# A change to a kernel

A Trainium2 kernel in raw Bass for eight cores. Each change is traced through the code before it is run; then its result is given, and at the end why.

## The inputs

From the reference program:

~~~python
kernel_name = 'mk_hybrid_d1_jaxref_r8_d144c7'
~~~

The reference program's inputs, by name, type and shape, before any split over the cores:

~~~text
L0_attn_a_x: float32 [4, 1024, 128]
L0_attn_a_ln1_w: float32 [128]
L0_attn_a_ln1_b: float32 [128]
L0_attn_a_ln2_w: float32 [128]
L0_attn_a_ln2_b: float32 [128]
L0_attn_a_time_decay: float32 [128]
L0_attn_a_time_first: float32 [128]
L0_attn_a_tmk: float32 [128]
L0_attn_a_tmv: float32 [128]
L0_attn_a_tmr: float32 [128]
L0_attn_a_att_kw: float32 [128, 128]
L0_attn_a_att_vw: float32 [128, 128]
L0_attn_a_att_rw: float32 [128, 128]
L0_attn_a_att_ow: float32 [128, 128]
L0_attn_a_f_tmk: float32 [128]
L0_attn_a_f_tmr: float32 [128]
L0_attn_a_f_kw: float32 [512, 128]
L0_attn_a_f_rw: float32 [128, 128]
L0_attn_a_f_vw: float32 [128, 512]
L0_attn_b_Wq: float32 [128, 128]
L0_attn_b_bq: float32 [128]
L0_attn_b_Wk: float32 [128, 128]
L0_attn_b_bk: float32 [128]
L0_attn_b_Wv: float32 [128, 128]
L0_attn_b_bv: float32 [128]
L0_attn_b_Wo: float32 [128, 128]
L0_attn_b_bo: float32 [128]
L0_attn_b_gamma: float32 [128]
L0_attn_b_beta: float32 [128]
L0_attn_b_rel_bias: float32 [16, 32, 32]
L0_ffn_gate: float32 [128, 8]
L0_ffn_W1: float32 [8, 128, 256]
L0_ffn_b1: float32 [8, 256]
L0_ffn_W2: float32 [8, 256, 128]
L0_ffn_b2: float32 [8, 128]
~~~

## The kernel

This version passes the check below. Parts that the changes do not touch are left out, as marked.

~~~python
from contextlib import ExitStack
import numpy as np
import concourse.bass as bass
from concourse import mybir
F32 = mybir.dt.float32
BF16 = mybir.dt.bfloat16
F32R = mybir.dt.float32r
ALU = mybir.AluOpType
ACT = mybir.ActivationFunctionType
AX = mybir.AxisListType
P = 128
CORES = 8
# ... lines 13 to 18 left out
CH = 512
NB = T // P
FB = 4
E, HB = 8, 2
# ... lines 23 to 42 left out
HALVES = 2
HQ, HS = NOWN // HALVES, SLOTS // HALVES
# ... lines 45 to 70 left out
(LN1W, LN1B, LN2W, LN2B, DECAY, FIRST, TMK, TMV, TMR, FTMK, FTMR, GAM, BET, BO, BQ, BK,
 BV, C_EPS, C_EPS2, C_ONE) = range(20)
def build(nc, x, w, out):
    with ExitStack() as ctx:
# ... lines 75 to 93 left out
        XP = sb("XP", [P, T])
# ... lines 95 to 121 left out
        negw, mix1, bqs = small[:, 0:1], small[:, 1:6], small[:, 6:7]
# ... lines 123 to 152 left out
        def vec(i):
            return at_col["vecs"][:, i:i + 1]
# ... lines 155 to 166 left out
        class Norm:
# ... lines 168 to 190 left out
            def pe_centre(self, e, c):
# ... lines 192 to 197 left out
                if self.own_first:
                    ps, blocks = (t.rearrange("p (a two n) -> p a two n", two=2, n=P) for t in (self.cent_ps(c), self.src(c)))
                    for side in range(2):
                        for k, part in enumerate(("centre_even", "centre_odd")):
                            m = e.matmul(ps[:, :, side, :], at_col[part], blocks[:, :, (side + k) % 2, :], start=(k == 0),
# ... lines 203 to 216 left out
            def act_scale(self, e, c):
# ... lines 218 to 222 left out
                if self.twice:
                    ins = e.activation(logs[:, 0, :], self.var_ps(c), ACT.Ln, scale=1.0 + EPS, bias=vec(C_EPS2))
                else:
                    ins = e.activation(logs[:, 0, :], self.var_ps(c), ACT.Ln, bias=vec(C_EPS))
                if self.keep:
                    ins = e.activation(logs[:, 1, :], self.var_ps(c), ACT.Ln, bias=vec(C_EPS))
# ... lines 229 to 231 left out
            def dve(self, e, c):
# ... lines 233 to 239 left out
                ins = e.tensor_tensor(dst, self.cent_ps(c), factors[:, 0, :], ALU.mult)
                if self.keep:
                    ins = e.tensor_tensor(self.keep(c), self.cent_ps(c), factors[:, 1, :], ALU.mult)
                ins.then_inc(self.normed, 1)
            def act_affine(self, e, c):
                e.wait_ge(self.normed, self.base + c + 1)
                e.activation(self.dst(c), self.bufs[c % self.nb][3], ACT.Identity, scale=vec(self.affine[0]),
                             bias=vec(self.affine[1])).then_inc(self.affined, 1)
# ... lines 248 to 263 left out
        class TimeMix:
# ... lines 265 to 290 left out
            def dve_prepare(self, e):
# ... lines 292 to 295 left out
                e.tensor_scalar(mix1, at_col["vecs"][:, TMK:FTMR + 1], -1.0, 1.0, ALU.mult, ALU.add)\
# ... lines 297 to 300 left out
                for m in range(3):
                    e.tensor_scalar(self.WM[:, m, 0, :], kvr[:, m, :], vec(TMK + m), None, ALU.mult)
                    last = e.tensor_scalar(self.WM[:, m, 1, :], kvr[:, m, :], mix1[:, m:m + 1], None, ALU.mult)
                last.then_inc(self.weights, 1)
            def act_prepare(self, e):
                e.activation(small[:, 7:8], vec(DECAY), ACT.Exp).then_inc(self.decay, 1)
                e.wait_ge(self.decay, 1)
                e.activation(negw, small[:, 7:8], ACT.Copy, scale=-1.0).then_inc(self.decay, 1)
            def pe_kvr(self, e, c):
# ... lines 310 to 319 left out
                for m, ps in enumerate((self.k(c), self.v(c), self.r_ps)):
                    for half, src in enumerate((self.hi(H, c), self.lo(H, c))):
                        last = e.matmul(ps, self.WM[:, m, half, :], src, start=(half == 0), stop=(half == 1),
# ... lines 323 to 333 left out
            def dve_exponents(self, e, c):
                ea, u = self.EA[c % 2], vec(FIRST)
# ... lines 336 to 340 left out
                e.tensor_tensor_scan(self.hi(self.PPC, c), negw.to_broadcast([P, TC]), self.k(c),
                                     self.PPC[:, c * TC:c * TC + 1], ALU.add, ALU.max).then_inc(self.max, 1)
# ... lines 343 to 345 left out
                e.scalar_tensor_tensor(out=self.PM[c % 2], in0=self.k(c), scalar=u, in1=self.lo(self.PPC, c),
                                       op0=ALU.add, op1=ALU.max).then_inc(self.pm, 1)
                e.scalar_tensor_tensor(out=ea[:, 0, :], in0=self.lo(self.PPC, c), scalar=negw,
                                       in1=self.hi(self.PPC, c), op0=ALU.add, op1=ALU.subtract)
                e.tensor_tensor(ea[:, 1, :], self.k(c), self.hi(self.PPC, c), ALU.subtract)
                e.wait_ge(self.pm, c + 1)
                e.scalar_tensor_tensor(out=ea[:, 3, :], in0=self.k(c), scalar=u, in1=self.PM[c % 2],
                                       op0=ALU.add, op1=ALU.subtract).then_inc(self.expo, 1)
            def pool_exponent(self, e, c):
                e.wait_ge(self.pm, c + 1)
                e.tensor_tensor(self.EA[c % 2][:, 2, :], self.lo(self.PPC, c), self.PM[c % 2],
                                ALU.subtract).then_inc(self.expo_pool, 1)
# ... lines 358 to 361 left out
            def dve_scans(self, e, c):
                ex = self.EA[c % 2]
                e.wait_ge(self.exped, c + 1)
                e.tensor_tensor(self.EV[c % 2], ex[:, 1, :], self.v(c), ALU.mult).then_inc(self.ev, 1)
                if c:
                    e.wait_ge(self.bb, c)
                e.tensor_tensor_scan(self.hi(self.BBC, c), ex[:, 0, :], ex[:, 1, :], self.BBC[:, c * TC:c * TC + 1],
                                     ALU.mult, ALU.add).then_inc(self.bb, 1)
# ... lines 370 to 372 left out
                e.tensor_tensor_scan(self.hi(self.AAC, c), ex[:, 0, :], self.EV[c % 2], self.AAC[:, c * TC:c * TC + 1],
                                     ALU.mult, ALU.add).then_inc(self.aa, 1)
                e.tensor_tensor(self.NV[c % 2], ex[:, 3, :], self.v(c), ALU.mult).then_inc(self.nv, 1)
            def pool_sums(self, e, c):
# ... lines 377 to 380 left out
                e.tensor_tensor(self.G3[c % 2], ex[:, 2, :], self.lo(self.BBC, c), ALU.mult).then_inc(self.den0, 1)
                e.wait_ge(self.den0, c + 1)
                e.tensor_tensor(self.G3[c % 2], self.G3[c % 2], ex[:, 3, :], ALU.add).then_inc(self.den, 1)
                e.wait_ge(self.aa, c + 1)
                e.tensor_tensor(self.G1[c % 2], ex[:, 2, :], self.lo(self.AAC, c), ALU.mult).then_inc(self.g, 1)
            def dve_den(self, e, c):
                e.wait_ge(self.sig, c + 1)
                e.wait_ge(self.den, c + 1)
                e.scalar_tensor_tensor(out=self.G3[c % 2], in0=self.SG[c % 2][:, 0, :], scalar=1.0, in1=self.G3[c % 2],
                                       op0=ALU.add, op1=ALU.mult).then_inc(self.num, 1)
                e.wait_ge(self.g, c + 1)
                e.wait_ge(self.nv, c + 1)
                e.tensor_tensor(self.NV[c % 2], self.NV[c % 2], self.G1[c % 2], ALU.add).then_inc(self.num, 1)
                e.wait_ge(self.num, 2 * c + 2)
                e.tensor_tensor(self.NV[c % 2], self.NV[c % 2], self.SG[c % 2][:, 1, :], ALU.mult).then_inc(self.numa, 1)
# ... lines 396 to 402 left out
            def dve_rw(self, e, c):
                e.wait_ge(self.inv, c + 1)
                e.wait_ge(self.numa, c + 1)
                e.tensor_tensor(self.G1[c % 2], self.NV[c % 2], self.RC[c % 2], ALU.mult).then_inc(self.rw, 1)
# ... lines 407 to 413 left out
            def dve_add(self, e, c):
                e.wait_ge(self.out, c + 1)
                e.tensor_tensor(tile(XP, c), self.o_ps, tile(XP, c), ALU.add).then_inc(self.added, 1)
        class ChannelMix:
# ... lines 418 to 430 left out
            def dve_prepare(self, e, _):
                e.wait_ge(s_c["cm"], 16)
                e.tensor_scalar(self.WR[:, 0, :], at_col["f_rw"], vec(FTMR), None, ALU.mult)
                e.tensor_scalar(self.WR[:, 1, :], at_col["f_rw"], mix1[:, 4:5], None, ALU.mult).then_inc(self.weights, 1)
            def dve_mix(self, e, c):
# ... lines 436 to 438 left out
                e.tensor_scalar(self.TK[c % 2], tile(H2, c), mix1[:, 3:4], None, ALU.mult).then_inc(self.tk, 1)
                e.wait_ge(self.tk, c + 1)
                e.scalar_tensor_tensor(out=self.XK[c % 2], in0=tile(H2, c, 1), scalar=vec(FTMK), in1=self.TK[c % 2],
                                       op0=ALU.mult, op1=ALU.add).then_inc(self.xk, 1)
# ... lines 443 to 468 left out
            def act_sigmoid(self, e, c):
# ... lines 470 to 478 left out
                e.activation(self.LG[c % 2], sg[:, 0, :], ACT.Ln, bias=vec(C_ONE)).then_inc(self.logged, 1)
                e.wait_ge(self.logged, c + 1)
                e.activation(self.LG[c % 2], self.LG[c % 2], ACT.Exp, scale=-1.0).then_inc(self.inv, 1)
            def dve_square(self, e, c):
                r = self.RL[c % 2][:, 0:2, :]
                e.wait_ge(self.relu, c + 1)
                e.tensor_tensor(r, r, r, ALU.mult).then_inc(self.sq_dve, 1)
            def pool_square(self, e, c):
                r = self.RL[c % 2][:, 2:4, :]
                e.wait_ge(self.relu, c + 1)
                e.tensor_tensor(r, r, r, ALU.mult).then_inc(self.sq_pool, 1)
            def pool_residual(self, e, c):
                e.wait_ge(tm.added, c + 1)
                e.tensor_tensor(tile(X, c), tile(X, c), tile(XP, c), ALU.add).then_inc(self.xs, 1)
# ... lines 493 to 504 left out
            def pool_sigmoid(self, e, c):
                t = self.SG[c % 2][:, 1, :]
                e.wait_ge(self.inv, c + 1)
                e.tensor_tensor(t, t, self.LG[c % 2], ALU.mult).then_inc(self.gate, 1)
            def dve_finish(self, e, c):
# ... lines 510 to 512 left out
                e.tensor_tensor(kv, self.o_ps, sigmoid, ALU.mult).then_inc(self.kv, 1)
                e.wait_ge(self.kv, c + 1)
                e.wait_ge(self.xs, c + 1)
                e.tensor_tensor(tile(X, c), kv, tile(X, c), ALU.add).then_inc(self.xa, 1)
# ... lines 517 to 520 left out
        class Experts:
# ... lines 522 to 546 left out
            def pool_lo(self, e, c):
                e.wait_ge(self.hi_in, self.t0 + c + 1)
                e.tensor_tensor(tile(h_lo, c), tile(self.h, c), tile(h_hi, c).bitcast(F32), ALU.subtract)\
# ... lines 550 to 565 left out
            def dve_gates(self, e, i):
# ... lines 567 to 585 left out
                def mark_first(marks, below):
                    step(e.scalar_tensor_tensor, out=KEY, in0=below, scalar=0.0, in1=order, op0=ALU.is_ge, op1=ALU.mult)
                    step(e.tensor_reduce, first, KEY, AX.X, ALU.max)
                    step(e.tensor_tensor, marks, KEY, over(first), ALU.is_equal)
                if part == 0:
                    e.wait_ge(self.logits, self.t0 + (q + 1) * CH // TC)
                    step(e.tensor_reduce, top, LG, AX.X, ALU.max)
                    step(e.tensor_tensor, LESS, LG, over(top), ALU.subtract)
                    mark_first(AT[:, 0], LESS)
                    step(e.scalar_tensor_tensor, out=REST, in0=AT[:, 0], scalar=NEVER, in1=LESS, op0=ALU.mult, op1=ALU.add)
                    step(e.tensor_reduce, diff, REST, AX.X, ALU.max)
                elif part == 1:
                    step(e.tensor_tensor, REST, REST, over(diff), ALU.subtract)
                    mark_first(AT[:, 1], REST)
                elif part == 2:
                    e.wait_ge(self.expd, self.q0 + q + 1)
                    step(e.tensor_scalar, both, ratio, 1.0, None, ALU.add)
                    step(e.reciprocal, pair_gates[:, 0], both)
                    step(e.tensor_tensor, pair_gates[:, 1], ratio, pair_gates[:, 0], ALU.mult)
                else:
                    e.wait_ge(self.zeroed, self.r0 + 1)
                    step(e.tensor_tensor, GATED, AT, pair_gates.unsqueeze(3).to_broadcast([P, 2, nb, E]), ALU.mult)
                    after_last()
                    e.tensor_tensor(PN, GATED[:, 0], GATED[:, 1], ALU.add)
                    step(e.tensor_tensor, G[:, :, 0:E], GATED[:, 0], GATED[:, 1], ALU.add)
                    step(e.tensor_tensor, KA, PN, G[:, :, 0:E], ALU.subtract)
                    step(e.tensor_copy, G[:, :, E:2 * E], KA)
                    step(e.tensor_tensor, G[:, :, 2 * E:3 * E], KA, G[:, :, E:2 * E], ALU.subtract)
# ... lines 614 to 631 left out
            def pe_z(self, e, s):
# ... lines 633 to 642 left out
                ps = self.z_ps[s % 2]
                for k in range(HB):
                    ks = slice(k * P, (k + 1) * P)
                    e.matmul(ps[:, k, :], w1_hi[:, ex, ks], h_hi[:, at], start=True, stop=False)
                    e.matmul(ps[:, k, :], w1_hi[:, ex, ks], h_lo[:, at], start=False, stop=False)
                    m = e.matmul(ps[:, k, :], w1_lo[:, ex, ks], h_hi[:, at], start=False, stop=True)
# ... lines 649 to 656 left out
            def act_relu(self, e, s):
# ... lines 658 to 661 left out
                for k in range(HB):
                    ins = e.activation(R[s % 2][:, k, :], self.z_ps[s % 2][:, k, :], ACT.Relu,
                                       bias=at_col["b1"][:, ex * HB + k:ex * HB + k + 1])
                ins.then_inc(self.relu, 1)
            def dve_gate(self, e, s):
# ... lines 667 to 671 left out
                for _, ks in self.cuts(s):
                    e.tensor_tensor(HGT[s % 2][:, ks, :], R[s % 2][:, ks, :],
                                    self.g_ps.unsqueeze(1).to_broadcast([P, ks.stop - ks.start, CH]),
                                    ALU.mult).then_inc(self.gated, 1)
# ... lines 676 to 690 left out
            def hid_lo_part(self, e, s, made):
                for i, ks in self.cuts(s):
                    e.wait_ge(self.hid_hi, self.s0 + s + i + 1)
                    e.tensor_tensor(HG_LO[:, s % NHG, ks, :], HGT[s % 2][:, ks, :], HG_HI[:, s % NHG, ks, :].bitcast(F32),
                                    ALU.subtract).then_inc(made, 1)
# ... lines 696 to 723 left out
            def dve_add(self, e, q):
                xc = self.x[:, q * CH:(q + 1) * CH]
                e.wait_ge(self.y, self.s0 + (q + 1) * E)
                e.tensor_tensor(xc, bank[self.yb[q]], xc, ALU.add).then_inc(self.added, 1)
# ... lines 728 to 760 left out
                        self.dve_gate(e, s + 1)
                    self.dve_hid_lo(e, s)
                    if s % E == E - 1 and s + 1 < self.steps:
                        self.dve_add(e, s // E)
        HALF = E // 2
        weight_parts = [[t[:, i * HALF:(i + 1) * HALF] for t in ts] for ts in ((w1_raw, w1_hi, w1_lo), (w2_raw, w2_hi, w2_lo))
                        for i in range(2)]
        def act_weights_hi(e, i):
            raw, hi, _ = weight_parts[i]
            if i % 2 == 0:
                e.wait_ge((s_w1, s_w2)[i // 2], 16)
            e.activation(hi, raw, ACT.Copy).then_inc(w_hi, 1)
        def dve_weights_lo(e, i):
            raw, hi, lo = weight_parts[i]
            e.wait_ge(w_hi, i + 1)
            e.tensor_tensor(lo, raw, hi.bitcast(F32), ALU.subtract).then_inc((w1_split, w2_split)[i // 2], 1)
        def dve_b2(e, _):
            e.wait_ge(s_c["f"], 16)
            n = [0]
            def step(ins):
                n[0] += 1
                ins.then_inc(b2_split, 1)
                e.wait_ge(b2_split, n[0])
            full = at_col["b2rep"]
            step(e.tensor_copy(b2p[:, :], full))
            for k in range(2):
                step(e.scalar_tensor_tensor(out=b2t[:, :], in0=b2p[:, :], scalar=at_col["b2_at"][:, k:k + 1],
                                            in1=(full, b2t[:, :])[k], op0=ALU.mult, op1=ALU.add))
                step(e.tensor_copy(b2p[:, :], b2t[:, :]))
        rel_mm, rel_read = sem("rel_product"), sem("rel_copied")
        rel_chain, rel_done = sem("rel_chain"), sem("rel_parts")
        rel_bank = (6, 7, 5, 6)
        def pe_rel(e, g):
            if g == 0:
                e.wait_ge(s_c["rel"], 16)
            if g == 3:
                e.wait_ge(rel_read, 1)
            e.matmul(bank[rel_bank[g]], rel[0:S, g * P:(g + 1) * P], grid[0:S, :], start=True, stop=True).then_inc(rel_mm, 1)
        def act_rel(e, g):
            e.wait_ge(rel_mm, g + 1 if g < 2 else HG)
            e.activation(RF[g], bank[rel_bank[g]], ACT.Copy, scale=GRID_SCALE).then_inc(rel_read, 1)
        def pool_rel(e, n):
            g, i = divmod(n, 4)
            f, p3 = RF[g], REL3[g]
            if n == 0:
                e.wait_ge(f1.parts, 2)
            if i == 0:
                e.wait_ge(rel_read, g + 1)
                e.tensor_scalar(p3[:, 0, :], f, 1.0, 1.0, ALU.mult, ALU.mult).then_inc(rel_chain, 1)
                return
            e.wait_ge(rel_chain, 3 * g + i)
            if i == 1:
                e.tensor_tensor(f, f, p3[:, 0, :], ALU.subtract).then_inc(rel_chain, 1)
            elif i == 2:
                e.tensor_scalar(p3[:, 1, :], f, 1.0, 1.0, ALU.mult, ALU.mult).then_inc(rel_chain, 1)
            else:
                e.tensor_tensor(p3[:, 2, :], f, p3[:, 1, :], ALU.subtract).then_inc(rel_done, 1)
        PR = [under_gated[:, i * 2 * CH:(i + 1) * 2 * CH].rearrange("p (a n) -> p a n", a=2) for i in range(NPR)]
        wk_space = work[:].rearrange("p a b c -> p (a b c)")
        wk_used = [0]
        def cut_work(n, dt=F32):
            a = wk_space[:, wk_used[0]:wk_used[0] + n]
            wk_used[0] += n
            assert wk_used[0] <= 4 * HB * CH
            return a if dt == F32 else a.bitcast(dt)
        dump = [[cut_work(CH // 2, BF16) for _ in range(2)] for _ in range(2)]
        NM = [cut_work(HS * HG).rearrange("p (s j) -> p s j", s=HS) for _ in range(2)]
        NU = [cut_work(HS * HG).rearrange("p (s j) -> p s j", s=HS) for _ in range(2)]
        NMAX = MAX_PARTS * HG
        N3 = [cut_work(HS * NMAX // 2, BF16).rearrange("p (s r) -> p s r", s=HS) for _ in range(2)]
        MXT = [cut_work(HQ // 2, BF16) for _ in range(2)]
        RCP = [cut_work(HS * HG).rearrange("p (s j) -> p s j", s=HS) for _ in range(2)]
        in_h = [[under_h[:, T * i + q * CH:T * i + (q + 1) * CH] for i in range(2)] for q in range(HALVES)]
        K3 = [[a[:, 0:CH // 2].bitcast(BF16), a[:, CH // 2:].bitcast(BF16), b[:, 0:CH // 2].bitcast(BF16)] for a, b in in_h]
        ATT = [b[:, CH // 2:].rearrange("p (s c) -> p s c", s=HS) for _, b in in_h]
        Q3 = [cst[g][:, 0:3 * HQ // 2].bitcast(BF16).rearrange("p (a n) -> p a n", a=3) for g in ("tm", "cm")]
        XO, HO = XP[:, 0:NOWN], XP[:, NOWN:T]
        KF = XP[:, 0:CH]
        QF = [HO[:, (1 - h) * HQ:(2 - h) * HQ] for h in range(HALVES)]
        OS = [X[:, i * CH:i * CH + HQ] for i in range(2)]
# ... lines 841 to 847 stand in the diff
        MAX_LATER = 2
        CHAIN, RATE = 9, 2.7
        pieces = [(u, i) for u, (half, _) in enumerate(GROUPS) for i in range(len(ITEMS[half]))]
        last_piece = [max(n for n, (v, _) in enumerate(pieces) if v == u) for u in range(len(GROUPS))]
        last_unit = [max(n for n, (v, _, _) in enumerate(UNITS) if v == u) for u in range(len(GROUPS))]
        entry = {0: [("centre", 1)], 2: [("variance", 1)], 6: [("norm", 1)], 8: [("values", 0)], 10: [("keys", 1)],
                 12: [("queries", 1)], 13: [("values", 1)], 16: [("bias", 0)]}
        events, made, late_maxima = [], [0], []
        def make_pieces(upto):
            while made[0] < min(upto, len(pieces)):
                n = made[0]
                events.extend((kind, 0, arg) for kind, arg in entry.get(n, ()))
                events.append(("piece", *pieces[n]))
                made[0] += 1
                final = made[0] == len(pieces)
                for u, at in enumerate(last_piece):
                    for i in range(PARTS):
                        if n == at + 1 + i // 2 or final and at + 1 + i // 2 > n:
                            events.append(("part", u, i))
                    turn_at = at + PARTS // 2 + MAX_LATER
                    if n == turn_at:
                        events.append(("max", u, 0))
                    elif final and turn_at > n:
                        late_maxima.append(u)
        first_unit = [min(n for n, (v, _, _) in enumerate(UNITS) if v == u) for u in range(len(GROUPS))]
        def due(n):
            return int(max(last_piece[u] + 1 + CHAIN - RATE * (m - n) for u, m in enumerate(first_unit) if m >= n or u == UNITS[int(n)][0]))
        done_with = {half: max(u for u, (h, _) in enumerate(GROUPS) if h == half) for half in range(HALVES)}
        for n in range(len(UNITS) + 9):
            if n < len(UNITS):
                for b in range(2):
                    make_pieces(due(n + b / 2))
                    events.append(("scores", UNITS[n][0], (n, b)))
                events.extend(("max", u, 0) for u in late_maxima)
                late_maxima.clear()
            if 2 <= n < len(UNITS) + 2:
                v, kk, ii = UNITS[n - 2]
                if ii == len(PACKS[GROUPS[v][0]][kk]) - 1:
                    events.append(("pv", v, kk))
            if n - 2 in last_unit:
                events.append(("copy_out", last_unit.index(n - 2), 0))
            if n - 4 in last_unit:
                events.append(("turn_out", last_unit.index(n - 4), 0))
            for half, u in done_with.items():
                if n - 6 == last_unit[u]:
                    events.append(("turn_att", u, half))
                if n - 7 == last_unit[u]:
                    events.append(("proj", u, half))
        RINGED = ("piece", "max", "keys", "queries", "bias", "turn_out", "turn_att", "proj")
        RING = (0, 4, 5)
        numbered, n = [], 0
        for ev in events:
            numbered.append((*ev, n))
            n += ev[0] in RINGED
        item_of = {ev[:3]: ev[3] for ev in numbered}
        pack_no = {}
        for u, k, _ in UNITS:
            pack_no.setdefault((u, k), len(pack_no))
        unit_no = {unit: n for n, unit in enumerate(UNITS)}
        PVB = bank[1]
        s_ps = (pair[1], pair[3])
        k_first, q_first = bank[5], bank[1]
        REL_LOADS = 16 * 3 * HG
        rel_rows = [slice(REL0 + p * SW, REL0 + (p + 1) * SW) for p in range(3)]
        def mask_rows(e, dst, q0, n, loaded):
            e.dma_start(dst[MASK0:MAX0].rearrange("p a b n -> p (a b) n"),
                        w["query_rows"][:, q0:q0 + n].unsqueeze(1).to_broadcast([2, NH, n])).then_inc(loaded, 16)
        def sp_attention_early(e):
            ln3.wait_normed(e, NT)
            e.wait_ge(w1_split, 2)
            e.wait_ge(w2_split, 2)
            keys = KK[REL0:REL0 + KEY_ROWS, :, :, :].rearrange("p a b n -> p (a b) n")
            e.dma_start(keys, w["key_rows"].unsqueeze(1).to_broadcast([KEY_ROWS, NH, T])).then_inc(A["key_rows"], 16)
            mask_rows(e, QL, 0, NOWN, A["mask_rows"])
            for g in range(HG):
                e.wait_ge(rel_done, g + 1)
                for p in range(3):
                    e.dma_start(QL[rel_rows[p], g, :, :], REL3[g][0:SW * HG, p, :]).then_inc(A["rel_ld"], 16)
        def sp_upper_bias(e):
            mask_rows(e, QU, NOWN, HQ, A["u_rel_ld"])
            for g in range(HG):
                for p in range(3):
                    e.dma_start(QU[rel_rows[p], g, :, :], REL3[g][(S - SW) * HG:, p, HQ:]).then_inc(A["u_rel_ld"], 16)
        def act_attention_early(e):
            e.activation(bqs, vec(BQ), ACT.Copy, scale=SCALE).then_inc(A["bqs"], 1)
        def pool_attention_early(e):
            ln3.wait_normed(e, NT)
            e.memset(VS[:, :, VG:VG + 32], 0.0)
            e.memset(VS[:, :, 0:VG].rearrange("p g (k w) -> p g k w", w=VW)[:, :, :, D:VW], 1.0).then_inc(A["prep"], 1)
        own = at_col["own"]
# ... lines 938 to 944 stand in the diff
            e.tensor_scalar(other_x, two[:, :, 1, :], own[:, 1:2], 1.0, ALU.mult, ALU.mult).then_inc(A["own_x"], 1)
            e.wait_ge(A["own_x"], 2)
            e.tensor_tensor(d, d, other_x, ALU.add).then_inc(A["own_x"], 1)
        wq = at_col["wqkv"].rearrange("p (m n) -> p m n", m=3)
        def pe_keys(e, h, ps=k_first, made=A["k_mm"]):
            if h == 0:
                e.wait_ge(s_c["at"], 16)
            ln4.wait_done(e, h + 1)
            e.matmul(ps, wq[:, 1, :], H[:, h * CH:(h + 1) * CH], start=True, stop=True).then_inc(made, 1)
# ... lines 954 to 969 stand in the diff
            e.matmul(ps[:, 0:HQ], wq[:, 0, :], own_h, start=True, stop=True).then_inc(made, 1)
        def act_queries(e, h, ps=q_first, made=(A["q_mm"], 1)):
            if h == 0:
                e.wait_ge(A["bqs"], 1)
# ... lines 974 to 987 stand in the diff
            for i in range(NB // HALVES):
                b = h * NB // HALVES + i
                m = e.matmul(PVB[:, i * P:(i + 1) * P], H[:, b * P:(b + 1) * P], wq[:, 2, :],
                             start=True, stop=True, skip_group_check=True)
            m.then_inc(A["v_mm"], 1)
        def act_values(e, h):
            e.wait_ge(A["prep"], 1)
            e.wait_ge(A["v_mm"], h + 1)
            for i in range(NB // HALVES):
                b = h * NB // HALVES + i
                dst = VS[:, :, b * HG * VW:(b + 1) * HG * VW].rearrange("p g (j w) -> p g j w", w=VW)[:, :, :, 0:D]
                src = PVB[:, i * P:(i + 1) * P].rearrange("p (g j d) -> p g j d", g=HG, j=HG)
                ins = e.activation(dst, src, ACT.Copy)
            ins.then_inc(A["vs"], 1)
        bias_out = small[:, 7:8]
        def sp_keys(e, h):
            if h == 0:
                e.wait_ge(A["key_rows"], 16)
            for p in range(3):
# ... lines 1007 to 1013 stand in the diff
        def lower_queries(h):
            return QL[:, :, :, h * HQ:(h + 1) * HQ]
        def query_rows(e, h, p, dst, loaded):
# ... lines 1017 to 1029 stand in the diff
            query_rows(e, 0, 1, lower_queries(0), A["q2_ld"])
        def sp_upper_queries(e):
            for p in range(3):
                query_rows(e, 1, p, QU, A["u_ld"])
        def sp_maxima(e, u):
            half, g = GROUPS[u]
            e.wait_ge(A["mxt"], u + 1)
            for dst in (lower_queries(half)[MAX0:ROWS, g], QU[MAX0:ROWS, g])[:1 + half]:
                e.dma_start(dst, MXT[u % 2][0:NMAX, :]).then_inc(nm_ld[u], 16)
        def query_columns(half, g, j, upper, q0, n):
            return (QU[:, g, j] if upper else lower_queries(half)[:, g, j])[:, q0:q0 + n]
        def pe_attention(e):
            e.wait_ge(A["key_rows"], 16)
            e.wait_ge(A["mask_rows"], 16)
            e.wait_ge(A["rel_ld"], REL_LOADS)
            e.wait_ge(A["k_ld"], 16 * 6)
            e.wait_ge(A["q0_ld"], 16 * 3)
            e.wait_ge(A["q_ld"], 16)
            e.wait_ge(A["q2_ld"], 16 * 2)
            e.wait_ge(f1.gated, f1.steps)
            e.wait_ge(A["k_split"], 1)
            e.wait_ge(A["q_f32"], 1)
            for kind, u, arg, no in numbered:
                half, g = GROUPS[u]
                if kind in RINGED:
                    bk = bank[RING[no % len(RING)]]
                    if no >= len(RING):
                        e.wait_ge(A["free"], no - len(RING) + 1)
                if kind == "piece":
                    if (half, g, arg) == (1, 0, 0):
                        e.wait_ge(A["k_ld"], 16 * 12)
                        e.wait_ge(A["q1_ld"], 16 * 6)
                        e.wait_ge(A["u_ld"], 16 * 6)
                        e.wait_ge(A["u_rel_ld"], REL_LOADS + 16)
                    for j, slot, k0, n, c0, _ in ITEMS[half][arg]:
                        m = e.matmul(bk[:, c0:c0 + n], query_columns(half, g, j, k0 >= CH, slot * P, P)[0:MAX0],
                                     KK[0:MAX0, g, j, k0:k0 + n], start=True, stop=True, skip_group_check=True)
                    m.then_inc(A["ready"], 1)
                elif kind == "max":
                    e.wait_ge(A["n3"], u + 1)
                    for i in range(HS):
                        m = e.transpose(bk.bitcast(BF16)[0:NMAX, i * P:(i + 1) * P], N3[u % 2][:, i, :], at_col["ident16"])
                    m.then_inc(A["ready"], 1)
                elif kind == "centre":
                    ln4.pe_centre(e, arg)
                elif kind == "variance":
                    ln4.pe_var(e, arg)
                elif kind == "keys":
                    pe_keys(e, arg, bk, A["ready"])
                elif kind == "queries":
                    pe_queries(e, arg, bk, A["ready"])
                elif kind == "values":
                    pe_values(e, arg)
                elif kind == "bias":
                    e.matmul(bk[:, 0:1], at_col["wo"], vec(BV), start=True, stop=True).then_inc(A["ready"], 1)
                elif kind == "scores":
                    no_unit, b = arg
                    _, k, i = UNITS[no_unit]
                    if b == 0 and no_unit == first_unit[u]:
                        e.wait_ge(nm_ld[u], 16 * (1 + half))
                    if b == 0 and no_unit >= 2:
                        e.wait_ge(A["exps"], no_unit - 1)
                    ps = s_ps[no_unit % 2][:, b, :]
                    for j, kb, q0, n, c0 in PACKS[half][k][i][b]:
                        masked = kb >= 4 * half and kb % 2 == 0
                        m = e.matmul(ps[:, c0:c0 + n], KK[0:ROWS, g, j, kb * P:(kb + 1) * P],
                                     query_columns(half, g, j, kb >= 4, q0, n)[0:ROWS], start=True, stop=not masked,
                                     skip_group_check=True)
                        if masked:
                            m = e.matmul(ps[:, c0:c0 + P], at_col["ident16"],
                                         at_col["mask_t"], start=False, stop=True, skip_group_check=True)
                    m.then_inc(A["scores"], 1)
                elif kind == "pv":
                    if u == 0 and arg == 0:
                        e.wait_ge(A["vs"], 2)
                    if arg == 0 and u:
                        e.wait_ge(A["os"], u)
                    pack = PACKS[half][arg]
                    e.wait_ge(A["exps"], unit_no[u, arg, len(pack) - 1] + 1)
                    parts = [(i, b, *part) for i, unit in enumerate(pack) for b, bk in enumerate(unit) for part in bk]
                    for i, b, j, kb, q0, n, c0 in sorted(parts, key=lambda p: (p[3], p[2])):
                        v0 = (kb * HG + j) * VW
                        m = e.matmul(PVB[32 * j:32 * j + 32, q0:q0 + n], VS[:, g, v0:v0 + 32],
                                     PR[unit_no[u, arg, i] % NPR][:, b, c0:c0 + n], start=(kb == 0),
                                     stop=(kb == 4 * half + 3), skip_group_check=True)
                    m.then_inc(A["pv"], 1)
                elif kind == "turn_out":
                    e.wait_ge(A["os"], u + 1)
                    for i in range(HS):
                        m = e.transpose(bk[:, i * P:(i + 1) * P], OS[u % 2][:, i * P:(i + 1) * P], at_col["ident"])
                    m.then_inc(A["ready"], 1)
                elif kind == "turn_att":
                    e.wait_ge(A["free"], item_of["turn_out", u, 0] + 1)
                    for i in range(HS):
                        m = e.transpose(bk[:, i * P:(i + 1) * P], ATT[half][:, i, :], at_col["ident"])
                    m.then_inc(A["ready"], 1)
                elif kind == "proj":
                    e.wait_ge(A["free"], item_of["turn_att", u, half] + 1)
                    e.matmul(bk[:, 0:HQ], at_col["wo"], ATTT[:, half * HQ:(half + 1) * HQ], start=True, stop=True)\
                        .then_inc(A["ready"], 1)
        def dve_attention(e):
            for kind, u, arg, no in numbered:
                half, g = GROUPS[u]
                if kind in RINGED:
                    bk = bank[RING[no % len(RING)]]
                    e.wait_ge(A["ready"], no + 1)
                if kind == "piece":
                    for i, (j, slot, k0, n, c0, masked) in enumerate(ITEMS[half][arg]):
                        dst = (NU if k0 >= CH else NM)[u % 2][:, slot, j:j + 1]
                        if masked:
                            if no >= 2:
                                e.wait_ge(A["free"], no - 1)
                            ins = e.tensor_tensor_reduce(dump[no % 2][i][:, 0:n], bk[:, c0:c0 + n], at_col["mask"][:, CH - n:],
                                                         1.0, 1e8 * NEG, ALU.add, ALU.max, dst)
                        else:
                            ins = e.tensor_reduce(dst, bk[:, c0:c0 + n], AX.X, ALU.max)
                    ins.then_inc(A["free"], 1)
                elif kind == "part":
                    dve_max_part(e, u, arg)
# ... lines 1149 to 1158 stand in the diff
                elif kind == "max":
                    if u >= 2:
                        e.wait_ge(nm_ld[u - 2], 16 * (1 + GROUPS[u - 2][0]))
                    e.tensor_copy(MXT[u % 2][0:NMAX, :], bk.bitcast(BF16)[0:NMAX, 0:HQ]).then_inc(A["mxt"], 1)
                    e.wait_ge(A["mxt"], u + 1)
                    e.sem_inc(A["free"], 1)
                elif kind == "turn_out":
                    v = bk[:, 0:HQ].rearrange("p (s j w) -> p s j w", s=HS, j=HG)
                    e.reciprocal(RCP[u % 2].unsqueeze(3), v[:, :, :, D:VW]).then_inc(A["rc"], 1)
                    e.wait_ge(A["rc"], u + 1)
                    o = ATT[half][:, :, g * 32:(g + 1) * 32].rearrange("p s (j d) -> p s j d", j=HG)
                    e.tensor_tensor(o, v[:, :, :, 0:D], RCP[u % 2].unsqueeze(3).to_broadcast([P, HS, HG, D]),
                                    ALU.mult).then_inc(A["free"], 1)
                elif kind == "turn_att":
                    e.tensor_copy(ATTT[:, half * HQ:(half + 1) * HQ], bk[:, 0:HQ]).then_inc(A["free"], 1)
                elif kind == "proj":
                    e.wait_ge(A["own_x"], 3)
                    e.scalar_tensor_tensor(out=tile(XO, half), in0=bk[:, 0:HQ], scalar=bias_out, in1=tile(XO, half),
                                           op0=ALU.add, op1=ALU.add).then_inc(A["att_done"], 1)
                    e.wait_ge(A["att_done"], 1 + sum(v < u for v in done_with.values()))
                    e.sem_inc(A["free"], 1)
        def dve_max_part(e, u, i):
            nm, nu, n3, n3c = NM[u % 2], NU[u % 2], N3[u % 2], A["n3c"]
            part = [n3[:, :, k * HG:(k + 1) * HG] for k in range(MAX_PARTS)]
            if i:
                e.wait_ge(n3c, (PARTS - 1) * u + i)
            if i == 0:
                e.wait_ge(A["free"], last_item[u] + 1)
                if u >= 2:
                    e.wait_ge(A["mxt"], u - 1)
                if GROUPS[u][0]:
                    e.tensor_tensor(nm, nm, nu, ALU.max).then_inc(n3c, 1)
                else:
                    e.sem_inc(n3c, 1)
            elif i == 1:
                e.tensor_scalar(part[0], nm, -1.0, None, ALU.mult).then_inc(n3c, 1)
            elif i == 2:
                e.scalar_tensor_tensor(out=part[1], in0=nm, scalar=-1.0, in1=part[0], op0=ALU.mult,
                                       op1=ALU.subtract).then_inc(n3c, 1)
            else:
                e.sem_inc(A["n3"], 1)
        last_item = [item_of["piece", u, len(ITEMS[half]) - 1] for u, (half, _) in enumerate(GROUPS)]
        def act_attention(e):
            for kind, u, arg, no in numbered:
                if kind == "keys":
                    act_keys(e, arg, bank[RING[no % len(RING)]], (A["ready"], no + 1))
                elif kind == "queries":
                    act_queries(e, arg, bank[RING[no % len(RING)]], (A["ready"], no + 1))
                elif kind == "values":
                    act_values(e, arg)
                elif kind == "scores" and arg[1] == 1:
                    n = arg[0]
                    e.wait_ge(A["scores"], 2 * (n + 1))
                    if n >= NPR:
                        e.wait_ge(A["pv"], pack_no[UNITS[n - NPR][:2]] + 1)
                    e.activation(PR[n % NPR], s_ps[n % 2][:, :, :], ACT.Exp).then_inc(A["exps"], 1)
                elif kind == "copy_out":
                    half = GROUPS[u][0]
                    e.wait_ge(A["pv"], pack_no[u, len(PACKS[half]) - 1] + 1)
                    if u == 0:
                        e.wait_ge(A["own_x"], 3)
                    if u >= 2:
                        e.wait_ge(A["ready"], item_of["turn_out", u - 2, 0] + 1)
                    e.activation(OS[u % 2], PVB[:, 0:HQ], ACT.Copy).then_inc(A["os"], 1)
        ln1 = Norm("ln1", NT, lambda c: tile(X, c), lambda c: tile(H, c, 1), lambda e, c: e.wait_ge(s_x[c], 16),
                   (0, 1, 0, 1), twice=True, affine=(LN1W, LN1B), keep=lambda c: tile(XP, c))
        tm = TimeMix()
        ln2 = Norm("ln2", NT, lambda c: tile(XP, c), lambda c: tile(H2, c, 1), lambda e, c: e.wait_ge(tm.added, c + 1),
                   (1,) * NT, affine=(LN2W, LN2B), bank_free=lambda e, c: ln1.wait_normed(e, NT), bufs=[LN2_BUFS])
        cm = ChannelMix()
        ln3 = Norm("ln3", NT, lambda c: tile(X, c), lambda c: tile(XP, c), lambda e, c: e.wait_ge(cm.xa, c + 1),
                   (0,) * NT, bank_free=lambda e, c: ln1.wait_normed(e, NT))
        f1 = Experts("f1", XP[:, :], T, ln3, X[:, :], (1, 0),
                     lambda e, s: e.wait_ge((tm.added, cm.relu)[s], NT),
                     lambda e, q: (ln2, ln3)[q].wait_normed(e, NT))
        def ln4_ready(e, c):
            e.wait_ge(s_c["at"], 16)
            e.wait_ge(f1.turned_s, 2)
            e.wait_ge(f1.added, c + 1)
        ln4 = Norm("ln4", HALVES, lambda c: chunk(X, c), lambda c: chunk(H, c), ln4_ready,
                   (1, 6), twice=True, affine=(GAM, BET), after=ln1, bufs=WIDE_BUFS, width=CH, var_banks=(5, 7), own_first=True)
        ln5 = Norm("ln5", NOWN // TC, lambda c: tile(XO, c), lambda c: tile(X, c),
                   lambda e, c: e.wait_ge(A["att_done"], c + 1), (1, 2), after=ln3)
# ... lines 1242 to 1347 left out
        def _(e):
            tm.dve_prepare(e)
            for stage, c in woven(
# ... lines 1351 to 1361 left out
                    (f1.dve_add, 107.94, 133.46), (ln4.dve, 116.27), (dve_keys, 121.62), (dve_queries, 124.46)):
# ... lines 1363 to 1389 left out
    after = np.where(np.arange(P)[None, :] > np.arange(P)[:, None], NEG, 0.0).astype(np.float32)
# ... lines 1391 to 1416 left out
def layouts(inp):
# ... lines 1418 to 1422 left out
    A, Bt, F = "L0_attn_a_", "L0_attn_b_", "L0_ffn_"
    consts = np.tile(np.array([EPS, EPS * EPS, 1.0, 0.0, 0.0], np.float32), (P, 1))
    vecs = [a[A + k] for k in VECS] + [a[Bt + k] for k in ("gamma", "beta", "bo")] \
        + [by_width(a[Bt + k]) for k in ("bq", "bk")] + [a[Bt + "bv"]]
# ... lines 1427 to 1472 left out
~~~

## The check

Each version is built for the chip and then run in the instruction-level simulator with its race detector on. The run must end, and the outputs must be finite and agree with the reference within bounds. A version can fail by a data race, a semaphore race, a deadlock, NaN or inf, wrong values, a read of memory that it has not written, or a refusal by the build. The simulator fills memory that was never written with NaN and refuses most reads of bytes that still belong to an earlier tile. The race detector takes semaphore waits and drains, with what follows from them, as order. Queue order serves between TensorE's matmuls and transposes, except in the row-tile case below; on another engine it does not order a compute instruction's write after an earlier compute instruction's read, whatever the distance. It also counts as data races, when nothing orders them, two engines on one PSUM bank and 32-partition quadrant, reads included; two matmuls from different row tiles of one tiling mode into one bank and quadrant; and two Pool instructions in which different Q7 cores both read or both write the same 16 partitions, the cores being counted from each operand's start partition. A wait on an engine's compute instruction covers its earlier compute instructions. Most reads of SBUF or PSUM bytes last written under another tensor's name are refused, padding included.

## Change 1, to the kernel above

~~~diff
--- before.py
+++ after.py
@@ -841,7 +841,7 @@
         ATTT = H[:, 0:NOWN]
         a_names = ("own_x", "k_mm", "k_hi", "k_split", "q_mm", "q_f32", "q_split", "vs", "prep", "v_mm", "q0_ld", "q_ld", "q1_ld", "q2_ld",
                    "k_ld", "u_ld", "rel_ld", "u_rel_ld", "key_rows", "mask_rows", "ready", "free", "n3", "n3c", "mxt", "scores", "exps", "pv",
-                   "os", "rc", "att_done", "bqs")
+                   "os", "rc", "att_done", "bqs", "k_f32", "k_split_2", "q_split_2")
         A = {n: sem(f"at_{n}") for n in a_names}
         nm_ld = [sem(f"at_max_rows{u}_loaded") for u in range(len(GROUPS))]
         PARTS = 4
@@ -938,7 +938,6 @@
         other_x = cut_work(NOWN).rearrange("p (s n) -> p s n", n=P)
         def pool_own_x(e):
             e.wait_ge(f1.added, 2)
-            e.wait_ge(A["k_split"], 6)
             d, two = (t.rearrange(r, n=P, **k) for t, r, k in (
                 (XO, "p (s n) -> p s n", {}), (X[:, :], "p (s two n) -> p s two n", {"two": 2})))
             e.tensor_scalar(d, two[:, :, 0, :], own[:, 0:1], 1.0, ALU.mult, ALU.mult).then_inc(A["own_x"], 1)
@@ -954,16 +953,26 @@
         def act_keys(e, h, ps=k_first, made=(A["k_mm"], 1)):
             e.wait_ge(*made)
             e.activation(K3[h][0], ps, ACT.Identity, bias=vec(BK)).then_inc(A["k_hi"], 1)
-        def dve_keys(e, h, ps=k_first):
-            e.wait_ge(A["k_hi"], h + 1)
             if h:
                 e.wait_ge(A["k_split"], 3)
-            e.scalar_tensor_tensor(out=KF, in0=ps, scalar=vec(BK), in1=K3[h][0], op0=ALU.add,
-                                   op1=ALU.subtract).then_inc(A["k_split"], 1)
-            e.wait_ge(A["k_split"], 3 * h + 1)
-            e.tensor_copy(K3[h][1], KF).then_inc(A["k_split"], 1)
-            e.wait_ge(A["k_split"], 3 * h + 2)
-            e.tensor_tensor(K3[h][2], KF, K3[h][1], ALU.subtract).then_inc(A["k_split"], 1)
+                e.activation(KF, ps, ACT.Identity, bias=vec(BK)).then_inc(A["k_f32"], 1)
+        def dve_keys(e, _):
+            k3, split = K3[0], A["k_split"]
+            e.wait_ge(A["k_hi"], 1)
+            e.scalar_tensor_tensor(out=KF, in0=k_first, scalar=vec(BK), in1=k3[0], op0=ALU.add,
+                                   op1=ALU.subtract).then_inc(split, 1)
+            e.wait_ge(split, 1)
+            e.tensor_copy(k3[1], KF).then_inc(split, 1)
+            e.wait_ge(split, 2)
+            e.tensor_tensor(k3[2], KF, k3[1], ALU.subtract).then_inc(split, 1)
+        def pool_keys(e):
+            k3, split = K3[1], A["k_split_2"]
+            e.wait_ge(A["k_f32"], 1)
+            e.tensor_tensor(KF, KF, k3[0], ALU.subtract).then_inc(split, 1)
+            e.wait_ge(split, 1)
+            e.tensor_scalar(k3[1], KF, 1.0, 1.0, ALU.mult, ALU.mult).then_inc(split, 1)
+            e.wait_ge(split, 2)
+            e.tensor_tensor(k3[2], KF, k3[1], ALU.subtract).then_inc(split, 1)
         def pe_queries(e, h, ps=q_first, made=A["q_mm"]):
             ln4.wait_done(e, h + 1)
             own_h = H[:, h * CH:(h + 1) * CH].rearrange("p (s two n) -> p s two n", two=2, n=P)[:, :, 0, :]
@@ -974,14 +983,22 @@
             e.wait_ge(*made)
             e.activation(Q3[h][:, 0, :], ps[:, 0:HQ], ACT.Identity, bias=bqs, scale=SCALE)
             e.activation(QF[h], ps[:, 0:HQ], ACT.Identity, bias=bqs, scale=SCALE).then_inc(A["q_f32"], 1)
-        def dve_queries(e, h):
-            n, q3 = 3 * h, Q3[h]
-            e.wait_ge(A["q_f32"], h + 1)
-            e.tensor_tensor(QF[h], QF[h], q3[:, 0, :], ALU.subtract).then_inc(A["q_split"], 1)
-            e.wait_ge(A["q_split"], n + 1)
-            e.tensor_copy(q3[:, 1, :], QF[h]).then_inc(A["q_split"], 1)
-            e.wait_ge(A["q_split"], n + 2)
-            e.tensor_tensor(q3[:, 2, :], QF[h], q3[:, 1, :], ALU.subtract).then_inc(A["q_split"], 1)
+        def dve_queries(e, _):
+            q3, split = Q3[0], A["q_split"]
+            e.wait_ge(A["q_f32"], 1)
+            e.tensor_tensor(QF[0], QF[0], q3[:, 0, :], ALU.subtract).then_inc(split, 1)
+            e.wait_ge(split, 1)
+            e.tensor_copy(q3[:, 1, :], QF[0]).then_inc(split, 1)
+            e.wait_ge(split, 2)
+            e.tensor_tensor(q3[:, 2, :], QF[0], q3[:, 1, :], ALU.subtract).then_inc(split, 1)
+        def pool_split_queries(e):
+            q3, split = Q3[1], A["q_split_2"]
+            e.wait_ge(A["q_f32"], 2)
+            e.tensor_tensor(QF[1], QF[1], q3[:, 0, :], ALU.subtract).then_inc(split, 1)
+            e.wait_ge(split, 1)
+            e.tensor_scalar(q3[:, 1, :], QF[1], 1.0, 1.0, ALU.mult, ALU.mult).then_inc(split, 1)
+            e.wait_ge(split, 2)
+            e.tensor_tensor(q3[:, 2, :], QF[1], q3[:, 1, :], ALU.subtract).then_inc(split, 1)
         def pe_values(e, h):
             if h:
                 e.wait_ge(A["vs"], 1)
@@ -1007,7 +1024,7 @@
                 if p == 0:
                     e.wait_ge(A["k_hi"], h + 1)
                 else:
-                    e.wait_ge(A["k_split"], 3 * h + p + 1)
+                    e.wait_ge(A[("k_split", "k_split_2")[h]], p + 1)
                 for r in [r for r in range(TERMS) if K_PARTS[r] == p]:
                     dst = KK[r:QK_ROWS:TERMS].rearrange("p a b n -> p (a b) n")[:, :, h * CH:(h + 1) * CH]
                     e.dma_start(dst, K3[h][p]).then_inc(A["k_ld"], 16)
@@ -1017,13 +1034,15 @@
             if p == 0:
                 e.wait_ge(A["q_f32"], h + 1)
             else:
-                e.wait_ge(A["q_split"], 3 * h + p + 1)
+                e.wait_ge(A[("q_split", "q_split_2")[h]], p + 1)
             for r in [r for r in range(TERMS) if Q_PARTS[r] == p]:
                 e.dma_start(dst[r:QK_ROWS:TERMS].rearrange("p a b n -> p (a b) n"), Q3[h][:, p, :]).then_inc(loaded, 16)
         def act_query_rows(e, _):
             query_rows(e, 0, 0, lower_queries(0), A["q0_ld"])
         def pool_queries(e):
             query_rows(e, 0, 2, lower_queries(0), A["q_ld"])
+            pool_keys(e)
+            pool_split_queries(e)
             for p in range(3):
                 query_rows(e, 1, p, lower_queries(1), A["q1_ld"])
         def sp_queries(e):
@@ -1149,10 +1168,12 @@
                 elif kind == "norm":
                     ln4.dve(e, arg)
                 elif kind == "keys":
-                    dve_keys(e, arg, bk)
+                    e.wait_ge(A["k_f32"], 1)
+                    e.wait_ge(A["free"], no)
                     e.sem_inc(A["free"], 1)
                 elif kind == "queries":
-                    dve_queries(e, arg)
+                    e.wait_ge(A["q_f32"], 2)
+                    e.wait_ge(A["free"], no)
                     e.sem_inc(A["free"], 1)
                 elif kind == "bias":
                     e.tensor_tensor(bias_out, bk[:, 0:1], vec(BO), ALU.add).then_inc(A["free"], 1)
~~~

### Trace

1. The diff, hunk by hunk.
 - `a_names` gains `k_f32`, `k_split_2`, `q_split_2`: three semaphores.
 - `pool_own_x` loses `wait_ge(A["k_split"], 6)`. It writes XO = XP[:, 0:NOWN] and `other_x`.
 - `act_keys` for h=1 gains a wait on k_split 3 and a second activation into KF = XP[:, 0:CH]. `dve_keys` keeps half 0 only; `pool_keys` does half 1 over K3[1].
 - `dve_queries` keeps half 0; `pool_split_queries` does half 1 over QF[1], Q3[1].
 - `sp_keys` and `query_rows` pick the semaphore by half.
 - `pool_queries` calls both Pool splits after half 0's DMA.
 - `dve_attention`: "keys" and "queries" become waits plus a `sem_inc` of `free`.

2. New semaphores: each name is in `a_names` and so is made by `A = {n: sem(...)}` before use. Three more are small growth; the total cannot be formed because other declarations are left out.

3. Does `pool_own_x` still start after every use of KF? KF lies over XO, so its first write `d` needs all KF readers done. The Pool program order is in left-out lines, but the passing version fixes it. There, `pool_own_x` waited for k_split 6, whose last three increments came from `dve_keys(e, 1, bk)` in `dve_attention`, which needed `ready` from `pe_attention`. `pe_attention` starts with `e.wait_ge(A["q_ld"], 16)`, and that increment comes from the first line of `pool_queries`. Had `pool_own_x` stood before `pool_queries`, the old kernel would have deadlocked. The printed DVE list entry `(dve_keys, 121.62)` is half 0, because the event in `entry` is ("keys", 1) alone. So `pool_queries` precedes `pool_own_x`.

4. Queue order on Pool does not order a write after an earlier read, so the waits must. After `pool_keys`' third instruction reads KF, `pool_split_queries` issues its first with q_split_2 += 1 and waits for 1; a wait on an engine's compute instruction covers its earlier compute instructions. Then `query_rows(e, 1, 2, ...)` waits for q_split_2 >= 3. When `pool_own_x` comes, all six split instructions are complete. Half 0's DVE reads of KF are covered too: k_f32 is incremented by an Act instruction behind `wait_ge(A["k_split"], 3)`, and Pool waited for k_f32. The removed wait is replaced by this chain.

5. `act_keys` h=1: Act waits for `ready` no+1, writes K3[1][0] (k_hi to 2), waits for k_split 3, writes KF (k_f32 to 1). Does KF race with `dve_keys`? Its third instruction, the last reader, brings k_split to 3. k_split now stops at 3, so no wait may ask for more: `sp_keys` h=0 asks for p+1 = 2, 3; `pe_attention` asks for 1. Earlier PE readers of XP are covered because `pe_attention` issued this matmul after the whole f1 phase, and `ready` covers earlier PE instructions. The K3[0] values are unchanged.

6. `pool_keys`: k_f32 >= 1 covers the earlier Act write of K3[1][0]. Instruction 1 gives KF - hi and split 1; waiting for 1 lets instruction 2 cast to K3[1][1]; waiting for 2 lets instruction 3 write K3[1][2] = KF - mid. The Trainium skill warns that consecutive Pool instructions are no barrier between Q7 cores; here every operand starts at partition 0 and each dependence has a wait anyhow. All operands are SBUF, so no PSUM reaches Pool. The `tensor_scalar` with 1.0, 1.0 to bf16 and mixed-dtype `tensor_tensor` are the forms `pool_rel` uses. Numerically, old DVE computed (ps + BK) - hi; the new path rounds ps + BK to fp32 in KF and subtracts hi. That differs at most by fp32 rounding.

7. Bytes of K3[1] were under h_hi/h_lo of the experts. Pool's writes follow k_f32, which follows Act's `ready` wait, so PE reads of f1 are ordered. DVE work before `dve_keys(0)` is ordered through k_split 3. ATT[1] takes the upper half of `b`, K3[1][2] the lower half: disjoint.

8. `pool_split_queries`: q_f32 >= 2 comes from `act_queries(1)`, whose preceding activation wrote Q3[1][:, 0]. Each step waits for its predecessor. QF[1] = XP[:, NOWN:NOWN+HQ], QF[0] the next HQ columns, KF below NOWN: no overlap. Consumers: SP's `sp_upper_queries` and Pool's own rows wait for q_f32 2, q_split_2 2 and 3; both reachable.

9. Deadlock on Pool? Pool now halts at k_f32 (event at piece 10) where it formerly halted at q_f32 2 (piece 12) for p=0. Work that stands behind `pool_queries` was already behind the later event, so only `prep` matters: values 0 is at piece 8, before both, and the old order had to provide it already. k_f32 needs Act past values 0 and item `ready`, neither fed by later Pool work. `act_attention`'s first `copy_out` waits for own_x 3, which needs queries 1 on Act; the same need existed before. `pe_attention` needs q_ld 16, which is issued ahead of `pool_keys`. No cycle appears.

10. The ring semaphore `free`: is `sem_inc` ordered with earlier engine increments? Each ringed item adds exactly one, so before item `no` the value goes to `no`, and `e.wait_ge(A["free"], no)` waits until the previous DVE instructions have landed. Example: with item number 11, free reaches 11, DVE waits for that and then makes 12. Every increment of `free` is on DVE, so a PE wait for no-2 cannot be met out of order.

11. Bank release: for keys, k_f32 >= 1 covers both Act reads of `bk`, and the later PE matmul into that bank waits for `free` of this item. For queries, q_f32 >= 2 covers both. DVE does not read `bk` in these two events. For half 0, `dve_keys` reads k_first only after k_hi 1, and PE waits for k_split 1 before using bank 5.

12. Did DVE instructions lose ordering that came from the old split waits? `part` 0 waits for `free` last_item+1; masked dumps wait for `free` no-1; RCP reuse is covered by `rc`; `proj` waits for own_x 3 before reading XO. The new `free` wait itself drains DVE at each event.

13. Weighing: no fault found. The riskiest new access is `pool_own_x`'s write to XO over KF after the removed wait; it closes with `e.wait_ge(A[("q_split", "q_split_2")[h]], p + 1)` at p=2 on Pool, given the order that `q_ld` forces. What remains is a left-out line that might still ask k_split or q_split for more than 3. The forecast is a pass.

Verdict before the run: it passes the check (chance of passing: 89 in 100).

### Result

The version passed the check. It also gave the right result on a Trainium2 chip.

## Why change 1 passed

A near version failed with a semaphore race:

~~~text
SemaphoreRace: DVE (I-2942) increments semaphore 143:at_free from 14 to 15 and is not ordered after PE (I-1488)'s wait for it >= 13, which can be met by DVE (I-3418) (incremented it to 13) and also by this update: on hardware the wait may pass after either.
~~~

From that version to this one:

~~~diff
--- before.py
+++ after.py
@@ -1170,7 +1170,9 @@
                 elif kind == "keys":
                     e.wait_ge(A["k_f32"], 1)
+                    e.wait_ge(A["free"], no)
                     e.sem_inc(A["free"], 1)
                 elif kind == "queries":
                     e.wait_ge(A["q_f32"], 2)
+                    e.wait_ge(A["free"], no)
                     e.sem_inc(A["free"], 1)
                 elif kind == "bias":
~~~

The place most easily broken is `free`, the semaphore by which PE learns that a ring bank may be rewritten. In the "keys" and "queries" events DVE now issues no compute of its own, only waits and `e.sem_inc(A["free"], 1)`. Nothing in `e.wait_ge(A["k_f32"], 1)` or `e.wait_ge(A["q_f32"], 2)` says that all of DVE's own earlier instructions, which carry `then_inc(A["free"], 1)` for preceding ring items, have completed. `e.wait_ge(A["free"], no)` says it: exactly `no` counts come before item `no`, so the bare increment can only be count `no + 1`.

The near version lacks those two lines. Its message names DVE's increment of `at_free` from 14 to 15, PE's wait for >= 13, and another DVE instruction that took it to 13: on hardware PE's wait may pass after either. Likely one of the pair is a bare `sem_inc`; the message does not say which instruction is which. The rule comes from the message; the PSUM page agrees that a sequencer-only increment is no completion signal for earlier engine work.

The dropped wait in `pool_own_x` is covered by Pool's own waits on `q_split_2`, provided `pool_queries` stands earlier, which is not printed.

The trace in hindsight. The forecast was right. Step 10 decided it: it found the count `no` before item `no` and the wait that holds the bare increment. Its closing reason is false by itself: in the near version too every increment of `free` is on DVE, and PE's wait could still be met by the wrong one; the two waits make the difference. Step 9 leaves a link unsaid where it says "which needs queries 1 on Act": `own_x` comes from `pool_own_x`, and given the Pool order of step 3 that stands behind `pool_queries`, whose waits include `q_f32` 2 in the old kernel and in the new. The no-cycle finding stands: the run ended, so Act passed queries 1 before the first `copy_out`. Step 12 is false in "drains DVE at each event": the new waits stand only in the "keys" and "queries" events. Step 3 infers the Pool order from a deadlock argument because the list is left out. The pass settles for the checker the doubts on Pool order and on any unseen wait above 3.

To carry over. When an engine's compute moves elsewhere and leaves a bare `sem_inc` on a counter that its other instructions raise on completion, check that the bare increment is ordered after the increments that each wait on the counter for a lower count relies on, as a wait for the exact earlier count before it ensures, or after that wait itself.
